# A change to a kernel

A Trainium2 kernel in raw Bass. Each change is traced through the code before it is run; then its result is given, and at the end why.

## The inputs

The reference program's inputs, by name, type and shape:

~~~text
L0_attn_x: float32 [2, 2048, 256]
L0_attn_Wq: float32 [3, 256, 256]
L0_attn_bq: float32 [3, 256]
L0_attn_Wk: float32 [3, 256, 256]
L0_attn_bk: float32 [3, 256]
L0_attn_Wv: float32 [3, 256, 256]
L0_attn_bv: float32 [3, 256]
L0_attn_Wo: float32 [3, 256, 256]
L0_attn_bo: float32 [3, 256]
L0_attn_omega: float32 [3, 16, 8]
L0_attn_ln1_g: float32 [3, 256]
L0_attn_ln1_b: float32 [3, 256]
L0_attn_ln2_g: float32 [3, 256]
L0_attn_ln2_b: float32 [3, 256]
L0_attn_W1: float32 [3, 256, 1024]
L0_attn_bf1: float32 [3, 1024]
L0_attn_W2: float32 [3, 1024, 256]
L0_attn_bf2: float32 [3, 256]
L0_ffn_wqkv: float32 [2, 256, 1536]
L0_ffn_q_scale: float32 [2, 64]
L0_ffn_k_scale: float32 [2, 64]
L0_ffn_wo: float32 [2, 512, 256]
L0_ffn_ln_g: float32 [2, 256]
L0_ffn_ln_b: float32 [2, 256]
L0_ffn_w1: float32 [2, 256, 1364]
L0_ffn_b1: float32 [2, 1364]
L0_ffn_w2: float32 [2, 682, 256]
L0_ffn_b2: float32 [2, 256]
L0_c: float32 [2, 256]
L0_wmod: float32 [256, 1536]
~~~

## The kernel

This version passes the check below. Parts that the changes do not touch are left out, as marked.

~~~python
from contextlib import ExitStack
import numpy as np
import concourse.bass as bass
from concourse import mybir
F = mybir.dt.float32
FR = mybir.dt.float32r
ALU = mybir.AluOpType
ACT = mybir.ActivationFunctionType
AX = mybir.AxisListType
NT, NC, D = 32, 8, 256
NG = 3 * NC
EPS = 1e-5
NEG = -1e30
HID = 682
SUB = 129
# ... lines 16 to 21 left out
def plan():
    o = []
    def weights(l, *names):
        for nm in names:
            o.extend(("wload", l, nm, p) for p in range(PIECE[nm]))
# ... lines 27 to 46 stand in the diff
        on_()
# ... lines 48 to 75 stand in the diff
        if g // NC < 2:
# ... lines 77 to 90 stand in the diff
        def weigh(t):
            j = t // 2
            if t % 2 == 0 and (4 * g + j) % 16:
                o.append(("inter", g, j))
            o.append(("sums", g, t))
# ... lines 96 to 107 stand in the diff
            if t == 5:
                o.append(("atl", g, 0))
            if t % 2 == 0 and (4 * g + t // 2) % 16 != 15:
                o.append(("state", g, t // 2))
            if t == 6:
                o.extend([("wo", g, 0), ("ln1", g, 0)])
            if t == 7:
                o.extend([("ln1n", g, 0), ("ln1g", g, 0)])
            if t in (2, 3, 6, 7):
                o.extend([("rec", g, t // 4, 2 * (t % 2)), ("rec", g, t // 4, 2 * (t % 2) + 1)])
# ... lines 118 to 123 stand in the diff
            o.extend(fill.pop(0))
        o.extend(pieces)
        weigh(7)
    def pieces_of(l, *names):
        return [[("wload", l, nm, p)] for nm in names for p in range(PIECE[nm])]
    o.extend([("consts",), ("cin",), ("pin", 0), ("pst", 0), ("pn", 0), ("mod",)])
    o.extend([("rows", 0)])
    weights(0, "wq", "wk")
# ... lines 132 to 138 stand in the diff
        nxt = g + 1 if g + 1 < NG else None
        ahead, later = [], []
        if l == 0 and c + 2 < NC:
            ahead = [[("pin", c + 2)], [("pst", c + 2)], [("pn", c + 2)], [("pm", c + 2)]]
        if g == 0:
            ahead += pieces_of(0, "w1", "w2")
        if c == NC - 1 and l < 2:
            ahead += pieces_of(l + 1, "wq", "wk", "wv")
            later = pieces_of(l + 1, "wo")
        if c == NC - 1 and l == 2:
            ahead += pieces_of(3, "wqkv")[:3]
# ... lines 150 to 160 stand in the diff
        for p in range(PIECE["wqkv"]):
            if not (l == 0 and p < 3):
                o.append(("wload", 3 + 2 * l, "wqkv", p))
        o.append(("rowsB", l))
# ... lines 165 to 176 left out
def attention(o, l):
    u0 = NT * l
    first, last = u0, u0 + NT - 1
    def has(u):
        return first <= u <= last
# ... lines 182 to 233 stand in the diff
    def turn(c):
        o.extend([("ft", l, c, 0), ("ft", l, c, 1)])
    norm(0)
    turn(0)
# ... lines 238 to 240 left out
        for hb in range(6):
# ... lines 242 to 253 left out
EVENTS = {
    "cin": ["cin"], "mod": ["mod_x", "mod_s", "mod_b", "mod_pe"], "mod2": ["mod2"],
    "rows": ["om"], "pst": ["p_ag", "p_rs"], "pn": ["p_n"], "pm": ["p_m0", "p_m1"],
    "xt": ["xt_pe", "xt_hi", "xt_lo"], "xb": ["xb"], "proj": ["proj_pe", "proj"], "feat": ["feat_pe", "feat"],
    "vp": ["vp_pe", "vp"], "kt": ["kt_pe", "kt"], "scan": ["scan", "qz"], "den": ["den_pe", "den"], "rec": ["rec"],
    "pairs": ["pairs_pe", "mask"], "sums": ["sums_pe"], "att": ["att", "at_hi"], "atl": ["at_lo"],
    "state": ["state_pe", "sbd"], "wo": ["wo_pe", "wo"],
# ... lines 261 to 269 stand in the diff
def events_of(kind, key):
    out = list(EVENTS.get(kind, ()))
    if kind == "fln":
        out = ["fln_ag", "fln_rs"] if len(key) == 1 else ["fs_ag", "fs_rs"]
    if kind == "up":
# ... lines 275 to 284 stand in the diff
def build(nc, ctx, ins, out):
    order = plan()
    count, nth = {}, {}
    staged = [tuple(key) for kind, *key in order if kind == "wload"]
# ... lines 289 to 294 left out
    S = {ev: ctx.enter_context(nc.semaphore("s_" + ev)) for ev in count}
    def on(ev, *key):
        return S[ev], nth[(ev, *key)]
# ... lines 298 to 303 left out
    TH, TL = sb("TH", [128, 2, 2, 4 * SUB], FR), sb("TL", [128, 2, 2, 4 * SUB], FR)
    R = sb("R", [128, 6, 512], FR)
    G = sb("G", [128, 25, 512])
# ... lines 307 to 346 left out
    REC = G[:, 24, :]
# ... lines 348 to 376 left out
    TAKES = {"xt": "xt_lo", "proj": "proj", "feat": "feat", "vp": "vp", "kt": "kt", "pairs": "mask", "den": "den",
             "wo": "wo", "ht": "ht_lo", "up": "relu",
             "bx": "bx_lo", "bq": "bq_a", "bkk": "bk_n", "bv": "bv", "bt": None, "bs": "sm_a", "bw": None,
             "bwo": "bwo",
             "ft": "ft_lo", "fgate": "gelu", "fup": "fgg"}
    ring, former, at = [4, 5, 6, 7], {}, 0
    for kind, *key in order:
        if kind == "phase":
# ... lines 385 to 398 stand in the diff
        return on(*held[(kind, *key)])
    def has_former(kind, *key):
        return held[(kind, *key)] is not None
# ... lines 402 to 442 left out
        for at, n, q, _ in w_src(ph, nm, p):
# ... lines 444 to 467 left out
    def wt(nm, a, n):
        o = REG[nm] + a
        return WH[:, o:o + n], WL[:, o:o + n]
# ... lines 471 to 474 left out
    def pair(ap):
        return ap.rearrange("p (t d) -> p t d", t=2)
# ... lines 477 to 507 left out
        lc, hb = divmod(n, 6)
# ... lines 509 to 513 left out
        if kind in ("pst", "ln1", "ln2", "fln"):
# ... lines 515 to 518 left out
    def walk(todo):
        for kind, *key in order:
            if kind in todo:
                todo[kind](*key)
    def tensor(e):
        def mm(o, l, r, start):
            return e.matmul(o, l, r, start=start, stop=True, skip_group_check=True)
        def mm3(o, l, r, start):
            mm(o, l[0], r[0], start)
            mm(o, l[0], r[1], False)
            return mm(o, l[1], r[0], False)
        def tr(o, i):
            return e.transpose(o, i, IDN)
        def turned(s, k, a, n):
            return TH[:, s, k, a:a + n], TL[:, s, k, a:a + n]
        def bank_free(*step):
            if has_former(*step):
                e.wait_ge(*given_back(*step))
# ... lines 537 to 539 left out
        def mod():
# ... lines 541 to 547 left out
        def xt(g, k):
# ... lines 549 to 558 left out
            i.then_inc(S["xt_pe"], 1)
        def proj(g, i):
            l, nm, m = g // NC, "wq" if i < 2 else "wk", i % 2
            if i == 0:
                e.wait_ge(*on("xt_lo", g, 1))
            if g % NC == 0:
                weights_ready(l, nm)
# ... lines 566 to 572 stand in the diff
            e.wait_ge(*on("proj", g, i))
            if g % NC == 0 and i == 0:
                e.wait_ge(*on("om", l))
            bank_free("feat", g, i)
            mm(P("feat", g, i), OM[:, l % 2, :], QF(i), True)
            mm(P("feat", g, i), HM, SQ(i), False).then_inc(S["feat_pe"], 1)
        def vp(g, i):
            if g % NC == 0:
                weights_ready(g // NC, "wv")
            bank_free("vp", g, i)
# ... lines 583 to 589 stand in the diff
            e.wait_ge(*on("feat", g, 3))
            bank_free("kt", g, i)
            p = P("kt", g, i)
# ... lines 593 to 596 left out
        def pairs(g, t):
            j, cols = t // 2, slice(128 * (t // 2), 128 * (t // 2) + 128)
# ... lines 599 to 608 left out
        def half_free(g, j):
            if j % 2 == 0:
                if g or j:
                    e.wait_ge(*on("att", *half_before(g, j // 2)))
# ... lines 613 to 634 left out
        def state(g, j):
            tile = 4 * g + j
            if j % 2 == 0:
                e.wait_ge(*on("kt", g, j // 2))
# ... lines 639 to 647 left out
        def den(g, i):
# ... lines 649 to 653 left out
        def wo(g, i):
            e.wait_ge(*on("at_lo", g, i))
            if g % NC == 0:
                weights_ready(g // NC, "wo")
            bank_free("wo", g, i)
# ... lines 659 to 665 stand in the diff
            e.wait_ge(*on("ln1g", g, i))
            bank_free("ht", g, i)
            for k in range(2):
                for j in range(2):
                    t = tr(pair(P("ht", g, i))[:, k, 128 * j:128 * j + 128], Z(g, i)[:, D * j + 128 * k:D * j + 128 * k + 128])
            t.then_inc(S["ht_pe"], 1)
        def up(g, hb):
            if hb == 0:
                e.wait_ge(*on("ht_lo", g, 1))
                if g % NC == 0:
# ... lines 676 to 682 stand in the diff
                if g:
                    e.wait_ge(*on("fin", g - 1, 1))
                if g % NC == 0:
# ... lines 686 to 692 left out
        def bx(u):
            l, t = divmod(u, NT)
            if t % 4 == 0:
                if l == 0:
                    e.wait_ge(*on("fm0", 2 * NC + t // 4, 0))
                    e.wait_ge(*on("fm1", 2 * NC + t // 4, 1))
                else:
                    e.wait_ge(*on("fe", 0, t // 4, 1))
            bank_free("bx", u)
            for k in range(2):
                i = tr(P("bx", u)[:, 128 * k:128 * k + 128], X[:, t, 128 * k:128 * k + 128])
            i.then_inc(S["bx_pe"], 1)
# ... lines 705 to 709 left out
        def bq(u):
            l, t = divmod(u, NT)
            e.wait_ge(*on("bx_lo", u))
            if t == 0:
                weights_ready(3 + 2 * l, "wqkv")
            bank_free("bq", u)
            qkv(P("bq", u), u, 0).then_inc(S["bq_pe"], 1)
        def bkk(u):
            bank_free("bkk", u)
            qkv(P("bkk", u), u, 512).then_inc(S["bk_pe"], 1)
        def bv(u):
            bank_free("bv", u)
            qkv(P("bv", u), u, 1024).then_inc(S["bv_pe"], 1)
        def bt(u, i):
            e.wait_ge(*(on("brot", u, i)))
            bank_free("bt", u, i)
            p = P("bt", u, i)
            for hp in range(4):
                t = tr(p[:, 128 * hp:128 * hp + 128], QS(i)[:, 128 * hp:128 * hp + 128])
# ... lines 729 to 736 stand in the diff
                hp = 128 * (2 * n + i)
                for kb in range(0 if u % 16 else 1, 2):
                    for par in range(2):
# ... lines 740 to 743 left out
            t.then_inc(S["bs_pe"], 1)
        def bw(u, q):
            e.wait_ge(*on("bp", u, q))
            bank_free("bw", u, q)
            p = P("bw", u, q)
            for i in range(2):
                for kb in range(0 if u % 16 else 1, 2):
                    a = 256 * i + 128 * kb
                    t = tr(p[:, a:a + 128], PR(q)[:, a:a + 128])
            t.then_inc(S["bw_pe"], 1)
        def bm(u, n):
            if n == 0:
                e.wait_ge(*on("bv", u))
                if u % NT:
                    e.wait_ge(*on("bo_v", u - 1))
# ... lines 759 to 767 left out
            t.then_inc(S["bm_pe"], 1)
        def bwo(u):
            l, t = divmod(u, NT)
            e.wait_ge(*on("bo_v", u))
            if t == 0:
                weights_ready(3 + 2 * l, "woB")
            bank_free("bwo", u)
            r = 2 * (u % 3)
            for i in range(4):
                t = mm3(P("bwo", u)[:, 0:256], (R[:, r, 128 * i:128 * i + 128], R[:, r + 1, 128 * i:128 * i + 128]),
                        wt("woB", 256 * i, 256), i == 0)
            t.then_inc(S["bwo_pe"], 1)
        def ft(l, c, k):
# ... lines 781 to 783 left out
                t = tr(P("ft", l, c, k)[:, 128 * j:128 * j + 128], tile_of(lambda i: ZS(c, i), j)[:, 128 * k:128 * k + 128])
            t.then_inc(S["ft_pe"], 1)
        def fgate(l, c, hb):
# ... lines 787 to 794 left out
        def fup(l, c, hb):
# ... lines 796 to 799 left out
        def fdn(l, c, hb):
            if hb == 0:
                if c >= 2:
                    e.wait_ge(*on("fe", l, c - 2, 1))
# ... lines 804 to 812 left out
        def phase(i):
            if i in (1, 3):
                e.wait_ge(*on("bwo", NT * (i // 2) + NT - 1))
                e.wait_ge(*on("bo_v", NT * (i // 2) + NT - 1))
            elif i == 0:
                e.wait_ge(*on("fin", NG - 1, 1))
                e.wait_ge(*on("sbd", NG - 1, 2))
                e.wait_ge(*on("att", NG - 1, 1))
            else:
                e.wait_ge(*on("fe", 0, NC - 1, 1))
# ... lines 823 to 826 left out
    def scalar(e):
# ... lines 828 to 832 left out
        def mod():
            e.wait_ge(s_c, 32)
            af(CT[:, 4:8], CT[:, 0:4], ACT.Exp, scale=-1.0).then_inc(S["mod_x"], 1)
        def turn_hi(step, key, slot, pe, hi):
# ... lines 837 to 847 stand in the diff
            if g % NC == 0 and i == 0:
                e.wait_ge(*rows_ready(l))
            if i < 2:
# ... lines 851 to 856 left out
            af(SQ(i), p, ACT.Square, bias=col).then_inc(S["proj"], 1)
        def feat(g, i):
# ... lines 859 to 864 left out
            if i < 2:
                af(FQ(m, 0), p, ACT.Exp, bias=BLN)
                af(FQ(m, 1), p, ACT.Exp, bias=BEV)
                af(FQ(m, 2), p, ACT.Exp, bias=BOD).then_inc(S["feat"], 1)
            else:
                af(FK(m), p, ACT.Exp, bias=BLN).then_inc(S["feat"], 1)
        def kt(g, i):
            e.wait_ge(*on("kt_pe", g, i))
            e.wait_ge(*on("feat_pe", g, 3))
            e.copy(QF(i), P("kt", g, i)).then_inc(S["kt"], 1)
        def den(g, i):
            e.wait_ge(*on("den_pe", g, i))
            if g or i:
                e.wait_ge(*on("at_lo", *half_before(g, i)))
# ... lines 879 to 901 stand in the diff
            if u % NT >= 3:
# ... lines 903 to 909 stand in the diff
            e.copy(QS(0), P("bq", u))
# ... lines 911 to 917 stand in the diff
            af(SQB(1), P("bkk", u), ACT.Square).then_inc(S["bk_a"], 1)
        def bl(u):
            s = SM[:, u % 4, :]
            e.wait_ge(*on("bk_s", u))
            own[0] += 1
# ... lines 923 to 941 stand in the diff
            e.wait_ge(*on("sm_v", u, q))
            if u % NT:
                e.wait_ge(*on("bw_pe", u - 1, q))
            for i in range(2):
                h = 4 * n + 2 * i + par
# ... lines 947 to 955 stand in the diff
            if u % 16:
                e.copy(PT(q), P("bw", u, q)).then_inc(S["bw_a"], 1)
            else:
                e.copy(pair(PT(q))[:, :, 128:256], pair(P("bw", u, q))[:, :, 128:256]).then_inc(S["bw_a"], 1)
        def bo(u):
            e.wait_ge(*on("bm_pe", u, 1))
            if u % NT >= 3:
                e.wait_ge(*on("bwo_pe", u - 3))
            e.copy(R[:, 2 * (u % 3), :], PS[:, 7, :]).then_inc(S["bo_a"], 1)
        def ft(l, c, k):
# ... lines 966 to 969 left out
        def fgate(l, c, hb):
# ... lines 971 to 976 left out
            af(GG(n), P("fgate", l, c, hb), ACT.Gelu, bias=BC[:, (l + 1) % 2, 8 + hb:9 + hb]).then_inc(S["gelu"], 1)
        def phase(i):
            if i in (1, 3):
                e.wait_ge(*on("bwo", NT * (i // 2) + NT - 1))
                e.wait_ge(*on("bo_v", NT * (i // 2) + NT - 1))
            elif i == 0:
                e.wait_ge(*on("fm0", NG - 1, 0))
                e.wait_ge(*on("fm1", NG - 1, 1))
# ... lines 985 to 992 stand in the diff
            own[0] += 1
            i.then_inc(own_v, 1)
# ... lines 995 to 997 left out
        def tt(o, a, b, op):
            return e.tensor_tensor(o, a, b, op)
# ... lines 1000 to 1047 left out
        def mod():
# ... lines 1049 to 1086 left out
        def pm(c):
# ... lines 1088 to 1090 left out
            n = mark(tt(pair(PB(1)), pair(PB(1)), bcast(MOD[:, b, D:2 * D], 2), ALU.mult))
            e.wait_ge(own_v, n)
            tt(xpair(c, 1), pair(PB(1)), bcast(MOD[:, b, 0:D], 2), ALU.add).then_inc(S["p_m1"], 1)
        def turn_lo(step, key, slot, hi, lo):
            e.wait_ge(*on(hi, *key))
# ... lines 1096 to 1106 stand in the diff
                e.wait_ge(s_ones, 1)
            if g % NC == 0 and i == 0:
                e.wait_ge(*rows_ready(l))
            e.wait_ge(*on("vp_pe", g, i))
# ... lines 1111 to 1116 left out
        def scan(g, m):
            e.wait_ge(*on("feat", g, 2 + m))
# ... lines 1119 to 1124 left out
        def rec(g, i, q):
            if q == 0:
                e.wait_ge(*on("den", g, i))
# ... lines 1128 to 1137 left out
        def att(g, i):
            e.wait_ge(*on("rec", g, i, 3))
            e.wait_ge(*on("sums_pe", g, 4 * i + 3))
            tt(REC, PS[:, 3, :], REC, ALU.mult).then_inc(S["att"], 1)
# ... lines 1142 to 1148 stand in the diff
            tt(SBD[:, new, :, :], pair(PS[:, 2, 0:256]), bcast(BM, 2), ALU.mult).then_inc(S["sbd"], 1)
        def wo(g, i):
            e.wait_ge(*on("wo_pe", g, i))
            e.wait_ge(*on("xb", g))
            if g >= 2 and i == 0:
                e.wait_ge(*on("zdone", g - 2, 1))
            tt(pair(Z(g, i)), pair(P("wo", g, i)), xpair(g % NC, i), ALU.add).then_inc(S["wo"], 1)
# ... lines 1156 to 1160 left out
        def ln1n(g, i):
            e.wait_ge(*on("ln1_rs", g, i))
            z = ztiles(g)[2 * i:2 * i + 2]
            scaled(z, z, mv("ln1", g, i)).then_inc(S["ln1n"], 1)
        def up(g, hb):
# ... lines 1166 to 1171 left out
            if low_half_on_vector(hb):
                e.wait_ge(*on("rh", g, hb))
                tt(R[:, r + 1, :], HF(n), R[:, r, :].bitcast(F), ALU.subtract).then_inc(S["lo_v"], 1)
        def fin(g, i):
            e.wait_ge(*on("dn_pe", g, 7))
            e.wait_ge(*on("hb2", g))
            tt(Z(g, i), PS[:, i, :], Z(g, i), ALU.add).then_inc(S["fin"], 1)
        def ln2(g):
            e.wait_ge(*on("fin", g, 1))
            stats(ztiles(g), ln_slot("ln2", (g,)), "ln2_ag")
        def ln2n(g):
            e.wait_ge(*on("ln2_rs", g))
            scaled(ztiles(g), ztiles(g), mv("ln2", g)).then_inc(S["ln2n"], 1)
        def fln(*key):
# ... lines 1186 to 1188 left out
                stats([[tile_of(PB, j)] for j in range(4)], ln_slot("fln", key), "fln_ag")
            else:
                l, c = key
                e.wait_ge(*on("bwo", NT * l + 4 * c + 3))
# ... lines 1193 to 1196 left out
        def fn(g):
            c = g % NC
            e.wait_ge(*on("fln_rs", g))
            scaled([[tile_of(PB, j)] for j in range(4)], [[X[:, 4 * c + j, :]] for j in range(4)], mv("fln", g)).then_inc(S["fn"], 1)
        def fm(g, i):
            if i == 0:
                return
            b, c = g % NC // 4, g % NC
            e.wait_ge(*on("fn", g))
# ... lines 1206 to 1212 stand in the diff
               TH[:, 0, :, a + 1:a + 129].bitcast(F), ALU.subtract)
            if u % NT >= 4:
                e.wait_ge(*on("bv_pe", u - 4))
            if u % 16 == 0:
                e.memset(TH[:, 0, 1, a:a + 1].bitcast(F), 0.0)
                e.memset(TL[:, 0, 1, a:a + 1].bitcast(F), 0.0).then_inc(S["bx_lo"], 1)
            else:
                b = SUB * ((u - 1) % 4) + 128
# ... lines 1221 to 1234 stand in the diff
            e.wait_ge(own_v, n)
            ts(s[:, 0:16], s[:, 0:16], 1e-24, None, ALU.max).then_inc(S["bk_s"], 1)
        def bn(u):
            s = SM[:, u % 4, :]
            y, t = s[:, 16:32], s[:, 32:48]
            e.wait_ge(*on("bl", u))
# ... lines 1241 to 1245 left out
            if u % NT:
                e.wait_ge(*on("bt_pe", u - 1, 1))
            e.wait_ge(own_v, n)
# ... lines 1249 to 1262 stand in the diff
            e.wait_ge(*on("bs_pe", u, n))
            for i in range(2):
                o = p[:, 256 * i + a0:256 * i + 256]
# ... lines 1266 to 1274 stand in the diff
            if u % 16:
# ... lines 1276 to 1282 stand in the diff
        def bol(u):
# ... lines 1284 to 1290 stand in the diff
        def fnn(l, c):
            e.wait_ge(*on("fs_rs", l, c))
            if c >= 2:
                e.wait_ge(*on("ft_pe", l, c - 2, 1))
            z = [tile_of(lambda i: ZS(c, i), j) for j in range(4)]
            scaled(shifted(c), [[a[:, 0:128], a[:, 128:256]] for a in z], mv("fln", l, c)).then_inc(S["fnn"], 1)
        def ft(l, c, k):
            turn_lo("ft", (l, c, k), c % 2, "ft_hi", "ft_lo")
        def fup(l, c, hb):
# ... lines 1300 to 1303 left out
            stt(GG(n), P("fup", l, c, hb), BC[:, (l + 1) % 2, hb:hb + 1], GG(n), ALU.add, ALU.mult).then_inc(S["fgg"], 1)
# ... lines 1305 to 1308 left out
            if low_half_on_vector(hb):
                e.wait_ge(*on("frh", l, c, hb))
                tt(R[:, r + 1, :], GG(n), R[:, r, :].bitcast(F), ALU.subtract).then_inc(S["flo_v"], 1)
        def fe(l, c, i):
            e.wait_ge(*on("fdn_pe", l, c, 5))
            e.wait_ge(*on("fxb", l, c))
            tt(xpair(c, i), pair(PS[:, 2 * (c % 2) + i, :]), xpair(c, i), ALU.add).then_inc(S["fe"], 1)
        def phase(i):
            if i in (1, 3):
                e.wait_ge(*on("bwo", NT * (i // 2) + NT - 1))
                e.wait_ge(*on("bwo_pe", NT * (i // 2) + NT - 1))
            elif i == 0:
                e.wait_ge(*on("fm0", NG - 1, 0))
                e.wait_ge(*on("fm1", NG - 1, 1))
                e.wait_ge(s_const[3], 16)
                e.wait_ge(s_xp, 16 * 2 * NC)
            else:
                e.wait_ge(*on("fe", 0, NC - 1, 1))
# ... lines 1327 to 1334 stand in the diff
        def mark(i):
            own[0] += 1
            i.then_inc(own_p, 1)
            return own[0]
        def tt(o, a, b, op):
            return e.tensor_tensor(o, a, b, op)
# ... lines 1341 to 1348 left out
        def rowsB(l):
# ... lines 1350 to 1352 left out
            else:
                e.wait_ge(*on("relu", NG - 1, 7))
# ... lines 1355 to 1363 left out
        def rsqrt(kind, key, ag, rs, tiles=4):
# ... lines 1365 to 1375 left out
        def pm(c):
# ... lines 1377 to 1381 left out
            tt(xpair(c, 0), pair(PB(0)), bcast(MOD[:, b, 0:D], 2), ALU.add).then_inc(S["p_m0"], 1)
        def xb(g):
            l = g // NC
            e.wait_ge(*on("xt_pe", g, 1))
# ... lines 1386 to 1389 left out
            t.then_inc(S["xb"], 1)
# ... lines 1391 to 1399 left out
        def ln1g(g, i):
            L = g // NC % 2
            e.wait_ge(*on("ln1n", g, i))
            gain(pair(Z(g, i)), BB[:, L, 2, :], BB[:, L, 3, :]).then_inc(S["ln1g"], 1)
        def hb2(g):
# ... lines 1405 to 1407 left out
            t.then_inc(S["hb2"], 1)
        def up(g, hb):
# ... lines 1410 to 1414 left out
            tt(R[:, r + 1, :], HF(n), R[:, r, :].bitcast(F), ALU.subtract).then_inc(S["lo_p"], 1)
        def ln2(g):
            rsqrt("ln2", (g,), "ln2_ag", "ln2_rs")
        def ln2g(g, i):
            L = g // NC % 2
            q = pair(Z(g, i))
            e.wait_ge(*on("ln2n", g))
# ... lines 1422 to 1424 left out
        def fx(g, i):
            L, b = g // NC % 2, g % NC // 4
            q, o = pair(Z(g, i)), pair(PB(i))
            e.wait_ge(*on("ln2n", g))
# ... lines 1429 to 1435 left out
        def fln(*key):
# ... lines 1437 to 1440 left out
        def fm(g, i):
# ... lines 1442 to 1444 left out
            e.wait_ge(*on("fn", g))
            gain(xpair(c, 0), MOD[:, b, 4 * D:5 * D], MOD[:, b, 3 * D:4 * D]).then_inc(S["fm0"], 1)
        def btab(u):
# ... lines 1448 to 1451 left out
            tt(t, t, QSB[:, u // NT, :], ALU.mult).then_inc(S["tab"], 1)
        def brot(u, i):
            q, o, T0 = heads(QS(i)), heads(T2(i)), 128 * i
            e.wait_ge(*(on("bk_n", u) if i else on("bq_a", u)))
            e.wait_ge(*on("tab", u))
            tt(o[:, :, 0:32], q[:, :, 32:64], bcast(TB[:, u % 3, T0 + 64:T0 + 96], 8), ALU.mult)
            n = mark(tt(o[:, :, 32:64], q[:, :, 0:32], bcast(TB[:, u % 3, T0 + 96:T0 + 128], 8), ALU.mult))
            e.wait_ge(*(on("bk_v", u) if i else on("bq_v", u)))
            e.wait_ge(own_p, n)
            tt(QS(i), SQB(i), T2(i), ALU.add).then_inc(S["brot"], 1)
        def bp(u, q):
            s, h, a0 = SM[:, u % 4, :], 4 * (q // 2) + q % 2, 0 if u % 16 else 128
            p = pair(PR(q))[:, :, a0:256]
            e.wait_ge(*on("rden", u, q))
            tt(p, p, s[:, 56 + h:59 + h:2].unsqueeze(2).broadcast_to([128, 2, 256 - a0]), ALU.mult).then_inc(S["bp"], 1)
        def fg(l, c, i):
# ... lines 1468 to 1470 left out
            e.wait_ge(*on("fnn", l, c))
            gain(pair(ZS(c, i)), BB[:, L, 0, :], BB[:, L, 1, :]).then_inc(S["fg"], 1)
        def fxb(l, c):
            e.wait_ge(*on("fnn", l, c))
# ... lines 1475 to 1477 left out
        def fup(l, c, hb):
# ... lines 1479 to 1483 left out
            tt(R[:, r + 1, :], GG(n), R[:, r, :].bitcast(F), ALU.subtract).then_inc(S["flo_p"], 1)
        def fo(l, c, i):
            b, q, o = c // 4, xpair(c, i), pair(XO(c, i))
            e.wait_ge(*on("fe", l, c, i))
# ... lines 1488 to 1491 left out
        def phase(i):
            if i in (1, 3):
                e.wait_ge(*on("bwo", NT * (i // 2) + NT - 1))
            elif i == 0:
                e.wait_ge(*on("fm0", NG - 1, 0))
                e.wait_ge(*on("fm1", NG - 1, 1))
                e.wait_ge(s_xp, 16 * 2 * NC)
            else:
                e.wait_ge(*on("fe", 0, NC - 1, 1))
# ... lines 1501 to 1503 left out
    def sync(e):
# ... lines 1505 to 1520 left out
        def pin(c):
# ... lines 1522 to 1524 left out
            for i in range(2):
                e.dma_start(pair(PB(i)), x_d[4 * c + 2 * i:4 * c + 2 * i + 2].rearrange("t p d -> p t d")).then_inc(s_xin, 16)
        def rows(l):
# ... lines 1528 to 1533 left out
            for i, nb in enumerate(("bv", "bo", "ln1_g", "ln1_b", "ln2_g", "ln2_b", "bf2")):
                e.dma_start(BB[:, l % 2, i, :], ins["L0_attn_" + nb][l:l + 1, :].broadcast_to([128, D])).then_inc(s, 16)
# ... lines 1536 to 1542 left out
        def rowsB(l):
            s, L = s_rowsB[l], (l + 1) % 2
            e.wait_ge(s_bz, l + 1)
            e.wait_ge(*(on("zdone", NG - 1, 1) if l else on("zdone", 2 * NC - 1, 1)))
            if l == 0:
                e.wait_ge(*on("sums_pe", NG - 1, 7))
                e.wait_ge(*on("state_pe", NG - 1, 2))
# ... lines 1550 to 1553 left out
            for i, nm in enumerate(("ln_g", "ln_b", "b2")):
                e.dma_start(BB[:, L, i, :], ins["L0_ffn_" + nm][l:l + 1, :].broadcast_to([128, D])).then_inc(s, 16)
# ... lines 1556 to 1573 left out
        def xl(g):
# ... lines 1575 to 1578 left out
            else:
                e.wait_ge(s_xp, 32 * c)
                e.wait_ge(*on("fn", g - 1))
            for i in range(2):
                e.dma_start(pair(PB(i)), x_d[4 * c + 2 * i:4 * c + 2 * i + 2].rearrange("t p d -> p t d")).then_inc(s_xin, 16)
# ... lines 1584 to 1588 left out
        def btab(u):
# ... lines 1590 to 1595 left out
        def bwo(u):
            l, t = divmod(u, NT)
            b, r = divmod(t, 16)
            e.wait_ge(*on("bwo", u))
            e.dma_start(xs_d[l][b, 1 + 128 * r:129 + 128 * r, :], X[:, t, 128:256]).then_inc(s_xs[t // 4], 16)
# ... lines 1601 to 1621 left out
        def phase(i):
# ... lines 1623 to 1641 left out
    def _(e):
        tensor(e)
    @block.scalar
    def _(e):
        scalar(e)
    @block.vector
    def _(e):
        vector(e)
    @block.gpsimd
    def _(e):
        gpsimd(e)
    @block.sync
    def _(e):
# ... lines 1655 to 1665 left out
    before = np.where(i[None, :] >= i[:, None], 0.0, NEG).astype(f)
# ... lines 1667 to 1696 left out
~~~

## The check

Each version is built for the chip and then run in the instruction-level simulator with its race detector on. The run must end, and the outputs must be finite and agree with the reference within bounds. A version can fail by a data race, a semaphore race, a deadlock, NaN or inf, wrong values, a read of memory that it has not written, or a refusal by the build. The simulator fills memory that was never written with NaN and refuses most reads of bytes that still belong to an earlier tile. The race detector takes semaphore waits and drains, with what follows from them, as order. Queue order serves between TensorE's matmuls and transposes, except in the row-tile case below; on another engine it does not order a compute instruction's write after an earlier compute instruction's read, whatever the distance. It also counts as data races, when nothing orders them, two engines on one PSUM bank and 32-partition quadrant, reads included; two matmuls from different row tiles of one tiling mode into one bank and quadrant; and two Pool instructions in which different Q7 cores both read or both write the same 16 partitions, the cores being counted from each operand's start partition. A wait on an engine's compute instruction covers its earlier compute instructions. Most reads of SBUF or PSUM bytes last written under another tensor's name are refused, padding included.

## Change 1, to the kernel above

~~~diff
--- before.py
+++ after.py
@@ -27,20 +27,17 @@
     def prologue(c):
         o.extend([("pin", c), ("pst", c), ("pn", c), ("pm", c)])
     def front(g):
-        return [[("proj", g, 0)], [("proj", g, 1)], [("feat", g, 0)], [("proj", g, 2)], [("feat", g, 1), ("proj", g, 3)],
+        return [[("proj", g, 0)], [("proj", g, 1)], [("feat", g, 0)], [("proj", g, 2)], [("feat", g, 1)], [("proj", g, 3)],
                 [("feat", g, 2), ("vp", g, 0), ("scan", g, 0)], [("feat", g, 3), ("vp", g, 1), ("scan", g, 1)]]
     def tail(g, last, nxt, fill):
         fill = list(fill)
         ahead = front(nxt) if nxt is not None else []
-        def on_(n=1):
-            for _ in range(n):
-                if ahead:
-                    o.extend(ahead.pop(0))
+        def on_():
+            if ahead:
+                o.extend(ahead.pop(0))
         def more():
             if fill:
                 o.extend(fill.pop(0))
-        if nxt is not None:
-            o.append(("xb", nxt))
         on_()
         if g is not None:
             o.append(("atl", g, 1))
@@ -48,28 +45,25 @@
         if g is not None:
             o.extend([("wo", g, 1), ("ln1", g, 1)])
         on_()
+        if g is not None:
+            o.extend([("ln1n", g, 1), ("ln1g", g, 1)])
         if last is not None:
             o.extend([("fin", last, 0), ("fin", last, 1)])
-        if g is not None:
-            o.extend([("ln1n", g, 1), ("ln1g", g, 1)])
         on_()
         more()
+        on_()
+        on_()
         if last is not None:
             o.append(("ln2", last))
-        on_()
-        if last is not None:
-            o.append(("ln2n", last))
-        on_()
         more()
         on_()
         if g is not None:
             o.extend([("ht", g, 0), ("ht", g, 1)])
+        on_()
+        if last is not None:
+            o.append(("ln2n", last))
         if nxt is not None:
             o.extend([("kt", nxt, 0), ("kt", nxt, 1)])
-        if g is not None:
-            o.append(("hb2", g))
-        if last is not None:
-            second_norm(last)
         while fill:
             more()
     def second_norm(g):
@@ -77,14 +71,14 @@
             o.extend([("ln2g", g, 0), ("ln2g", g, 1)])
         else:
             o.extend([("xl", g), ("fx", g, 0), ("fx", g, 1), ("xst", g), ("fln", g), ("fn", g), ("fm", g, 0), ("fm", g, 1)])
-    def units(g, ffn, nxt, fill):
+    def units(g, ffn, last, nxt, fill):
         fill = list(fill)
         pieces = []
         if ffn is not None:
-            pieces = [("up", ffn, 0), ("up", ffn, 1)]
-            for hb in range(2, 8):
-                pieces += [("dn", ffn, hb - 2), ("up", ffn, hb)]
-            pieces += [("dn", ffn, 6), ("dn", ffn, 7)]
+            pieces = [("up", ffn, 0), ("up", ffn, 1), ("up", ffn, 2)]
+            for hb in range(3, 8):
+                pieces += [("dn", ffn, hb - 3), ("up", ffn, hb)]
+            pieces += [("dn", ffn, 5), ("dn", ffn, 6), ("dn", ffn, 7)]
         def piece():
             if pieces:
                 o.append(pieces.pop(0))
@@ -96,12 +90,16 @@
             if t % 4 == 3:
                 o.append(("att", g, t // 4))
         if g is None:
+            if last is not None:
+                second_norm(last)
+            if ffn is not None:
+                o.append(("hb2", ffn))
             o.extend(pieces)
             return
         for t in range(8):
             o.append(("pairs", g, t))
             if t == 7 and nxt is not None:
-                o.extend([("xt", nxt, 0), ("xt", nxt, 1)])
+                o.extend([("xt", nxt, 0), ("xt", nxt, 1), ("xb", nxt)])
             piece()
             if t in (1, 5):
                 o.append(("den", g, t // 4))
@@ -118,6 +116,10 @@
             piece()
             if t:
                 weigh(t - 1)
+            if t == 2 and last is not None:
+                second_norm(last)
+            if t == 5 and ffn is not None:
+                o.append(("hb2", ffn))
             if t % 2 and fill:
                 o.extend(fill.pop(0))
         while fill:
@@ -132,7 +134,7 @@
     o.extend([("pm", 0), ("mod2",), ("pin", 1), ("pst", 1), ("pn", 1), ("pm", 1)])
     weights(0, "wv")
     o.append(("rows", 1))
-    o.extend([("xt", 0, 0), ("xt", 0, 1)])
+    o.extend([("xt", 0, 0), ("xt", 0, 1), ("xb", 0)])
     tail(None, None, 0, [pieces_of(0, "wo")[0]])
     for g in range(NG):
         l, c = divmod(g, NC)
@@ -150,11 +152,11 @@
         if g and c == 0:
             w = pieces_of(l, "w1", "w2")
             later = [sum(w[:4], []), sum(w[4:], [])]
-        if c == 0 and l == 1:
+        if c == 1 and l == 1:
             later += [[("rows", 2)]]
-        units(g, g - 1 if g else None, nxt, ahead)
+        units(g, g - 1 if g else None, g - 2 if g > 1 else None, nxt, ahead)
         tail(g, g - 1 if g else None, nxt, later)
-    units(None, NG - 1, None, [])
+    units(None, NG - 1, NG - 2, None, [])
     o.extend([("fin", NG - 1, 0), ("fin", NG - 1, 1), ("ln2", NG - 1), ("ln2n", NG - 1)])
     second_norm(NG - 1)
     for l in range(2):
@@ -182,52 +184,73 @@
     def put(u, *step):
         if has(u):
             o.append((step[0], u) + step[1:])
-    put(first, "bx")
-    put(first + 1, "bx")
-    put(first + 2, "bx")
-    for u in (first, first + 1):
-        put(u, "btab")
-        put(u, "bq")
-        put(u, "brot", 0)
-        put(u, "bkk")
-        put(u, "bl")
-        put(u, "bn")
-        put(u, "brot", 1)
-        put(u, "bv")
-        put(u, "bt", 0)
-        if u == first:
-            put(u, "bt", 1)
-    for u in range(first, last + 3):
+    def turn(u):
+        put(u, "bx")
+        put(u, "bxa")
+        put(u, "bxl")
+    def project(u):
+        for step in ("btab", "bq", "bqa", "bqv", ("brot", 0), "bkk", "bka", "bkv", "bl", "bn", ("brot", 1), "bv", "bva",
+                     ("bt", 0), "bqt"):
+            put(u, *(step if isinstance(step, tuple) else (step,)))
+    for u in range(first, first + 3):
+        turn(u)
+    project(first)
+    put(first, "bt", 1)
+    put(first, "bkt")
+    project(first + 1)
+    for u in range(first, last + 2):
+        put(u + 2, "btab")
         put(u, "bs", 0)
-        put(u, "sm", 0)
-        put(u, "sm", 1)
         put(u + 1, "bt", 1)
-        put(u + 2, "btab")
         put(u + 2, "bq")
+        put(u - 1, "bw", 2)
+        put(u - 1, "bw", 3)
+        put(u, "bs", 1)
+        put(u + 2, "bkk")
+        put(u - 1, "bm", 1)
+        put(u + 2, "bv")
+        put(u + 3, "bx")
+        put(u, "bw", 0)
+        put(u, "bw", 1)
+        put(u - 1, "bwo")
+        put(u + 2, "bt", 0)
+        put(u, "bm", 0)
+        put(u + 1, "bkt")
+        put(u, "se", 0)
+        put(u - 1, "bwa", 3)
+        put(u + 2, "bqa")
+        put(u, "se", 1)
+        put(u - 1, "bo")
+        put(u + 2, "bka")
+        put(u, "se", 2)
+        put(u + 2, "bl")
+        put(u + 2, "bva")
+        put(u + 3, "bxa")
+        put(u, "bwa", 1)
+        put(u, "se", 3)
+        put(u, "sx", 0)
+        put(u, "sx", 1)
+        put(u - 1, "bwv", 2)
+        put(u, "rp", 0)
+        put(u, "sx", 2)
+        put(u + 2, "bqv")
+        put(u, "rp", 1)
+        put(u, "sx", 3)
+        put(u - 1, "bol")
+        put(u + 2, "bkv")
+        put(u, "bwv", 0)
+        put(u + 2, "bn")
+        put(u, "rp", 2)
+        put(u + 2, "bqt")
+        put(u - 1, "bwx")
+        put(u + 3, "bxl")
+        put(u, "rp", 3)
         put(u, "bp", 0)
-        put(u - 1, "bw", 2)
-        put(u, "bs", 1)
-        put(u, "sm", 2)
+        put(u + 2, "brot", 0)
         put(u, "bp", 1)
-        put(u + 2, "brot", 0)
-        put(u + 2, "bkk")
-        put(u + 2, "bl")
-        put(u - 1, "bw", 3)
-        put(u, "sm", 3)
-        put(u - 1, "bm", 1)
-        put(u + 2, "bn")
-        put(u + 2, "bv")
-        put(u - 1, "bo")
-        put(u + 3, "bx")
         put(u, "bp", 2)
         put(u + 2, "brot", 1)
-        put(u, "bw", 0)
-        put(u - 1, "bol")
-        put(u, "bw", 1)
-        put(u + 2, "bt", 0)
         put(u, "bp", 3)
-        put(u, "bm", 0)
-        put(u - 1, "bwo")
 def hidden(o, l):
     def norm(c):
         o.extend([("fs", l, c), ("fln", l, c), ("fnn", l, c), ("fg", l, c, 0), ("fg", l, c, 1), ("fxb", l, c)])
@@ -261,9 +284,11 @@
     "ln1": ["ln1_ag", "ln1_rs"], "ln1n": ["ln1n"], "ln1g": ["ln1g"], "ht": ["ht_pe", "ht_hi", "ht_lo"], "hb2": ["hb2"],
     "up": ["up_pe", "relu", "rh"], "dn": ["dn_pe"], "fin": ["fin"], "ln2": ["ln2_ag", "ln2_rs"], "ln2n": ["ln2n"],
     "ln2g": ["zdone"], "fx": ["zdone"], "fln": ["fln_ag", "fln_rs"], "fn": ["fn"],
-    "bx": ["bx_pe", "bx_hi", "bx_lo"], "btab": ["tab"], "bq": ["bq_pe", "bq_a", "bq_v"],
-    "bkk": ["bk_pe", "bk_a", "bk_s"], "bl": ["bl"], "bn": ["bk_n", "bk_v"], "brot": ["brot"], "bv": ["bv_pe", "bv"], "bs": ["bs_pe"], "sm": ["sm_v", "sm_a"],
-    "bp": ["rden", "bp"], "bm": ["bm_pe"], "bo": ["bo_a"], "bol": ["bo_v"], "bwo": ["bwo_pe", "bwo"],
+    "bx": ["bx_pe"], "bxa": ["bx_hi"], "bxl": ["bx_lo"], "btab": ["tab"], "bq": ["bq_pe"],
+    "bqa": ["bq_a"], "bqv": ["bq_v"], "brot": ["brot"], "bkk": ["bk_pe"], "bka": ["bk_a"], "bkv": ["bk_s"], "bl": ["bl"],
+    "bn": ["bk_n", "bk_v"], "bv": ["bv_pe"], "bva": ["bv"], "bt": ["bt_pe"], "bqt": ["bt_q"], "bkt": ["bt_k"],
+    "bs": ["bs_pe"], "sx": ["sm_v"], "se": ["sm_a"], "rp": ["rden"], "bp": ["bp"], "bw": ["bw_pe"], "bwa": ["bw_a"],
+    "bwv": ["bw_v"], "bm": ["bm_pe"], "bo": ["bo_a"], "bol": ["bo_v"], "bwo": ["bwo_pe"], "bwx": ["bwo"],
     "fg": ["fg"], "fxb": ["fxb"], "fnn": ["fnn"], "ft": ["ft_pe", "ft_hi", "ft_lo"],
     "fgate": ["fgate_pe", "gelu"], "fup": ["fup_pe", "fgg", "frh"], "fdn": ["fdn_pe"], "fe": ["fe"], "fo": ["fo"],
 }
@@ -275,10 +300,6 @@
         out.append("lo_v" if low_half_on_vector(key[1]) else "lo_p")
     if kind == "fup":
         out.append("flo_v" if low_half_on_vector(key[2]) else "flo_p")
-    if kind == "bt":
-        out = ["bt_pe", "bt_k" if key[1] else "bt_q"]
-    if kind == "bw":
-        out = ["bw_pe", "bw_a" if key[1] % 2 else "bw_v"]
     if kind == "fm":
         out.append("fm1" if key[1] else "fm0")
     return out
@@ -385,14 +406,14 @@
             ring, at = ([4, 5, 6, 7], 0) if key[0] in (1, 3) else ([0, 1, 2, 3, 4, 5, 6], 0)
         if kind not in TAKES:
             continue
-        taken = TAKES[kind] or events_of(kind, key)[1]
+        taken = TAKES[kind] or ("bt_" + "qk"[key[1]] if kind == "bt" else "bw_" + "va"[key[1] % 2])
         for q in ((0, 1) if kind in ("pairs", "bs") else (None,)):
             b = ring[at % len(ring)]
             at += 1
             place = (kind, *key) if q is None else (kind, *key, q)
             bank[place] = b
             held[place] = former.get(b)
-            former[b] = (taken, key[0], 2 * key[1] + q) if kind == "bs" else (taken, *key)
+            former[b] = (taken, key[0], 2 * key[1] + q) if kind == "bs" else (taken, key[0]) if kind == "bt" else (taken, *key)
     def P(kind, *key):
         return PS[:, bank[(kind, *key)], :]
     def given_back(kind, *key):
@@ -566,7 +587,7 @@
             bank_free("proj", g, i)
             for k in range(2):
                 t = mm3(P("proj", g, i), [a[:, 256 * k + 128 * m:256 * k + 128 * m + 128] for a in wt(nm, 0, 512)],
-                        turned(0, k, 0, 512), k == 0)
+                        turned(g % 2, k, 0, 512), k == 0)
             t.then_inc(S["proj_pe"], 1)
         def feat(g, i):
             l = g // NC
@@ -583,7 +604,7 @@
             p = P("vp", g, i)
             for j in range(2):
                 for k in range(2):
-                    t = mm3(p[:, D * j:D * j + D], turned(0, k, 128 * (2 * i + j), 128),
+                    t = mm3(p[:, D * j:D * j + D], turned(g % 2, k, 128 * (2 * i + j), 128),
                             [a[:, 256 * k:256 * k + 256] for a in wt("wv", 0, 512)], j == 0 and k == 0)
             t.then_inc(S["vp_pe"], 1)
         def kt(g, i):
@@ -659,7 +680,7 @@
             p = P("wo", g, i)
             for j in range(2):
                 for k in range(2):
-                    t = mm3(p[:, D * j:D * j + D], turned(1, k, 128 * (2 * i + j), 128),
+                    t = mm3(p[:, D * j:D * j + D], turned(g % 2, k, 128 * (2 * i + j), 128),
                             [a[:, 256 * k:256 * k + 256] for a in wt("wo", 0, 512)], j == 0 and k == 0)
             t.then_inc(S["wo_pe"], 1)
         def ht(g, i):
@@ -676,7 +697,7 @@
                     weights_ready(g // NC, "w1")
             bank_free("up", g, hb)
             for k in range(2):
-                t = mm3(P("up", g, hb), wt("w1", 1024 * k + 128 * hb, 128), turned(0, k, 0, 512), k == 0)
+                t = mm3(P("up", g, hb), wt("w1", 1024 * k + 128 * hb, 128), turned(g % 2, k, 0, 512), k == 0)
             t.then_inc(S["up_pe"], 1)
         def dn(g, hb):
             if hb == 0:
@@ -729,8 +750,8 @@
             t.then_inc(S["bt_pe"], 1)
         def bs(u, n):
             if n == 0:
-                e.wait_ge(*on("bt_q", u, 0))
-                e.wait_ge(*on("bt_k", u, 1))
+                e.wait_ge(*on("bt_q", u))
+                e.wait_ge(*on("bt_k", u))
             for par in range(2):
                 bank_free("bs", u, n, par)
             for i in range(2):
@@ -837,11 +858,9 @@
             return e.copy(TH[:, slot, key[-1], 0:512], P(step, *key)).then_inc(S[hi], 1)
         def xt(g, k):
             e.wait_ge(*on("xt_pe", g, k))
-            if g and k == 0:
-                e.wait_ge(*on("vp_pe", g - 1, 1))
-                if g > 1:
-                    e.wait_ge(*on("up_pe", g - 2, 7))
-            turn_hi("xt", (g, k), 0, "xt_pe", "xt_hi")
+            if g > 1 and k == 0:
+                e.wait_ge(*on("up_pe", g - 2, 7))
+            turn_hi("xt", (g, k), g % 2, "xt_pe", "xt_hi")
         def proj(g, i):
             l = g // NC
             e.wait_ge(*on("proj_pe", g, i))
@@ -879,23 +898,20 @@
             af(REC, P("den", g, i), ACT.Identity, bias=BEPS).then_inc(S["den"], 1)
         def att(g, i):
             e.wait_ge(*on("att", g, i))
-            if g:
-                e.wait_ge(*on("wo_pe", g - 1, i))
-            e.copy(TH[:, 1, :, 256 * i:256 * i + 256], pair(REC)).then_inc(S["at_hi"], 1)
+            if i == 0:
+                e.wait_ge(*on("vp_pe", g, 1))
+            e.copy(TH[:, g % 2, :, 256 * i:256 * i + 256], pair(REC)).then_inc(S["at_hi"], 1)
         def ht(g, i):
             e.wait_ge(*on("ht_pe", g, i))
-            if i == 0:
-                if g:
-                    e.wait_ge(*on("up_pe", g - 1, 7))
-                e.wait_ge(*on("vp_pe", min(g + 1, NG - 1), 1))
-            e.copy(TH[:, 0, :, 256 * i:256 * i + 256], pair(P("ht", g, i))).then_inc(S["ht_hi"], 1)
+            e.wait_ge(*on("wo_pe", g, 1))
+            e.copy(TH[:, g % 2, :, 256 * i:256 * i + 256], pair(P("ht", g, i))).then_inc(S["ht_hi"], 1)
         def up(g, hb):
             n = n_hb(g, hb)
             e.wait_ge(*on("up_pe", g, hb))
             if n >= 2:
                 e.wait_ge(*lo_event(*hb_at(n - 2)))
             af(HF(n), P("up", g, hb), ACT.Relu, bias=BC[:, g // NC % 2, 4 + hb:5 + hb]).then_inc(S["relu"], 1)
-        def bx(u):
+        def bxa(u):
             e.wait_ge(*on("bx_pe", u))
             if u % NT >= 4:
                 e.wait_ge(*on("bv_pe", u - 4))
@@ -903,7 +919,7 @@
                 e.wait_ge(*on("bx_lo", u - 3))
             a = 1 + SUB * (u % 4)
             e.copy(TH[:, 0, :, a:a + 128], P("bx", u)[:, 0:256].rearrange("p (k n) -> p k n", k=2)).then_inc(S["bx_hi"], 1)
-        def bq(u):
+        def bqa(u):
             e.wait_ge(*on("bq_pe", u))
             if u % NT:
                 e.wait_ge(*on("bt_pe", u - 1, 0))
@@ -911,7 +927,7 @@
             if u % NT:
                 e.wait_ge(*on("brot", u - 1, 0))
             af(SQB(0), P("bq", u), ACT.Square).then_inc(S["bq_a"], 1)
-        def bkk(u):
+        def bka(u):
             e.wait_ge(*on("bk_pe", u))
             if u % NT:
                 e.wait_ge(*on("brot", u - 1, 1))
@@ -923,19 +939,17 @@
             af(s[:, 16:32], s[:, 0:16], ACT.Ln).then_inc(own_a, 1)
             e.wait_ge(own_a, own[0])
             af(s[:, 16:32], s[:, 16:32], ACT.Exp, scale=-0.5).then_inc(S["bl"], 1)
-        def bv(u):
+        def bva(u):
             e.wait_ge(*on("bv_pe", u))
             if u % NT >= 3:
                 e.wait_ge(*on("bm_pe", u - 3, 1))
             e.copy(VB(u), P("bv", u)).then_inc(S["bv"], 1)
-        def bt(u, i):
-            if i == 0:
-                return
+        def bkt(u):
             e.wait_ge(*on("bt_pe", u, 1))
             if u % NT >= 2:
                 e.wait_ge(*on("bs_pe", u - 2, 1))
             e.copy(KT(u), P("bt", u, 1)).then_inc(S["bt_k"], 1)
-        def sm(u, q):
+        def se(u, q):
             n, par = divmod(q, 2)
             a0 = 0 if u % 16 else 128
             s, p = SM[:, u % 4, :], P("bs", u, n, par)
@@ -947,9 +961,7 @@
                 t = af(PR(q)[:, 256 * i + a0:256 * i + 256], p[:, 256 * i + a0:256 * i + 256], ACT.Exp,
                        bias=s[:, 40 + h:41 + h], scale=s[:, 16 + h:17 + h], acc=s[:, 48 + h:49 + h])
             t.then_inc(S["sm_a"], 1)
-        def bw(u, q):
-            if q % 2 == 0:
-                return
+        def bwa(u, q):
             e.wait_ge(*on("bw_pe", u, q))
             if u % NT:
                 e.wait_ge(*on("bm_pe", u - 1, q // 2))
@@ -985,8 +997,10 @@
                 e.wait_ge(s_xp, 16 * 2 * NC)
             else:
                 e.wait_ge(*on("fe", 0, NC - 1, 1))
-        walk({"mod": mod, "xt": xt, "proj": proj, "feat": feat, "kt": kt, "den": den, "att": att, "ht": ht, "up": up, "bx": bx, "bq": bq,
-              "bkk": bkk, "bl": bl, "bv": bv, "bt": bt, "sm": sm, "bw": bw, "bo": bo, "ft": ft, "fgate": fgate, "phase": phase})
+            if i in (0, 2):
+                e.preload_act_table_set("natural_log_exp_and_others")
+        walk({"mod": mod, "xt": xt, "proj": proj, "feat": feat, "kt": kt, "den": den, "att": att, "ht": ht, "up": up, "bxa": bxa,
+              "bqa": bqa, "bka": bka, "bl": bl, "bva": bva, "bkt": bkt, "se": se, "bwa": bwa, "bo": bo, "ft": ft, "fgate": fgate, "phase": phase})
     def vector(e):
         own = [0]
         def mark(i):
@@ -1096,11 +1110,11 @@
             k = key[-1]
             tt(TL[:, slot, k, 0:512], P(step, *key), TH[:, slot, k, 0:512].bitcast(F), ALU.subtract).then_inc(S[lo], 1)
         def xt(g, k):
-            turn_lo("xt", (g, k), 0, "xt_hi", "xt_lo")
+            turn_lo("xt", (g, k), g % 2, "xt_hi", "xt_lo")
         def ht(g, i):
             e.wait_ge(*on("ht_hi", g, i))
             cols = slice(256 * i, 256 * i + 256)
-            tt(TL[:, 0, :, cols], pair(P("ht", g, i)), TH[:, 0, :, cols].bitcast(F), ALU.subtract).then_inc(S["ht_lo"], 1)
+            tt(TL[:, g % 2, :, cols], pair(P("ht", g, i)), TH[:, g % 2, :, cols].bitcast(F), ALU.subtract).then_inc(S["ht_lo"], 1)
         def vp(g, i):
             l = g // NC
             if g == 0 and i == 0:
@@ -1142,7 +1156,7 @@
         def atl(g, i):
             e.wait_ge(*on("at_hi", g, i))
             cols = slice(256 * i, 256 * i + 256)
-            tt(TL[:, 1, :, cols], pair(REC), TH[:, 1, :, cols].bitcast(F), ALU.subtract).then_inc(S["at_lo"], 1)
+            tt(TL[:, g % 2, :, cols], pair(REC), TH[:, g % 2, :, cols].bitcast(F), ALU.subtract).then_inc(S["at_lo"], 1)
         def state(g, j):
             new = (4 * g + j + 1) % 2
             e.wait_ge(*on("state_pe", g, j))
@@ -1206,7 +1220,7 @@
             n = mark(tt(xpair(c, i), xpair(c, i), bcast(MOD[:, b, 4 * D:5 * D], 2), ALU.mult))
             e.wait_ge(own_v, n)
             tt(xpair(c, i), xpair(c, i), bcast(MOD[:, b, 3 * D:4 * D], 2), ALU.add).then_inc(S["fm1"], 1)
-        def bx(u):
+        def bxl(u):
             a = SUB * (u % 4)
             e.wait_ge(*on("bx_hi", u))
             tt(TL[:, 0, :, a + 1:a + 129], P("bx", u)[:, 0:256].rearrange("p (k n) -> p k n", k=2),
@@ -1221,14 +1235,14 @@
                 e.wait_ge(*on("bx_lo", u - 1))
                 e.tensor_copy(TH[:, 0, 1, a:a + 1], TH[:, 0, 1, b:b + 1].bitcast(F))
                 e.tensor_copy(TL[:, 0, 1, a:a + 1], TL[:, 0, 1, b:b + 1].bitcast(F)).then_inc(S["bx_lo"], 1)
-        def bq(u):
+        def bqv(u):
             s = SM[:, u % 4, :]
             e.wait_ge(*on("bq_a", u))
             n = mark(e.tensor_reduce(s[:, 0:8], heads(SQB(0)), AX.X, ALU.add))
             e.wait_ge(*on("tab", u))
             e.wait_ge(own_v, n)
             tt(heads(SQB(0)), heads(QS(0)), bcast(TB[:, u % 3, 0:64], 8), ALU.mult).then_inc(S["bq_v"], 1)
-        def bkk(u):
+        def bkv(u):
             s = SM[:, u % 4, :]
             e.wait_ge(*on("bk_a", u))
             n = mark(e.tensor_reduce(s[:, 8:16], heads(SQB(1)), AX.X, ALU.add))
@@ -1249,14 +1263,12 @@
             tt(heads(QS(1)), heads(P("bkk", u)), inner(s[:, 24:32], 64), ALU.mult).then_inc(S["bk_n"], 1)
             e.wait_ge(*on("bk_n", u))
             tt(heads(SQB(1)), heads(QS(1)), bcast(TB[:, u % 3, 128:192], 8), ALU.mult).then_inc(S["bk_v"], 1)
-        def bt(u, i):
-            if i:
-                return
+        def bqt(u):
             e.wait_ge(*on("bt_pe", u, 0))
             if u % NT >= 2:
                 e.wait_ge(*on("bs_pe", u - 2, 1))
             e.tensor_copy(QT(u), P("bt", u, 0)).then_inc(S["bt_q"], 1)
-        def sm(u, q):
+        def sx(u, q):
             n, par = divmod(q, 2)
             a0, h = 0 if u % 16 else 128, 4 * n + par
             s, p = SM[:, u % 4, :], P("bs", u, n, par)
@@ -1266,9 +1278,7 @@
                 k = mark(e.tensor_tensor_reduce(o, o, MSK[:, a0:256], 1.0, NEG, ALU.add, ALU.max, s[:, 32 + h + 2 * i:33 + h + 2 * i]))
             e.wait_ge(own_v, k)
             stt(s[:, 40 + h:43 + h:2], s[:, 32 + h:35 + h:2], -1.0, s[:, 16 + h:19 + h:2], ALU.mult, ALU.mult).then_inc(S["sm_v"], 1)
-        def bw(u, q):
-            if q % 2:
-                return
+        def bwv(u, q):
             e.wait_ge(*on("bw_pe", u, q))
             if u % NT:
                 e.wait_ge(*on("bm_pe", u - 1, q // 2))
@@ -1276,7 +1286,7 @@
                 e.tensor_copy(PT(q), P("bw", u, q)).then_inc(S["bw_v"], 1)
             else:
                 e.tensor_copy(pair(PT(q))[:, :, 128:256], pair(P("bw", u, q))[:, :, 128:256]).then_inc(S["bw_v"], 1)
-        def bp(u, q):
+        def rp(u, q):
             s, h = SM[:, u % 4, :], 4 * (q // 2) + q % 2
             e.wait_ge(*on("sm_a", u, q))
             e.reciprocal(s[:, 56 + h:59 + h:2], s[:, 48 + h:51 + h:2]).then_inc(S["rden"], 1)
@@ -1284,7 +1294,7 @@
             r = 2 * (u % 3)
             e.wait_ge(*on("bo_a", u))
             tt(R[:, r + 1, :], PS[:, 7, :], R[:, r, :].bitcast(F), ALU.subtract).then_inc(S["bo_v"], 1)
-        def bwo(u):
+        def bwx(u):
             t = u % NT
             e.wait_ge(*on("bwo_pe", u))
             tt(X[:, t, :], P("bwo", u)[:, 0:256], X[:, t, :], ALU.add).then_inc(S["bwo"], 1)
@@ -1327,8 +1337,8 @@
                 e.wait_ge(*on("fdn_pe", 0, NC - 1, 5))
         walk({"consts": consts, "wload": wload, "mod": mod, "mod2": mod2, "pst": pst, "pn": pn, "pm": pm, "xt": xt,
               "ht": ht, "vp": vp, "scan": scan, "rec": rec, "pairs": pairs, "att": att, "atl": atl, "state": state, "wo": wo, "ln1": ln1, "ln1n": ln1n, "up": up,
-              "fin": fin, "ln2": ln2, "ln2n": ln2n, "fln": fln, "fn": fn, "fm": fm, "bx": bx, "bq": bq, "bkk": bkk, "bn": bn,
-              "bt": bt, "sm": sm, "bw": bw, "bp": bp, "bol": bol, "bwo": bwo, "fnn": fnn, "ft": ft, "fup": fup, "fe": fe,
+              "fin": fin, "ln2": ln2, "ln2n": ln2n, "fln": fln, "fn": fn, "fm": fm, "bxl": bxl, "bqv": bqv, "bkv": bkv, "bn": bn,
+              "bqt": bqt, "sx": sx, "bwv": bwv, "rp": rp, "bol": bol, "bwx": bwx, "fnn": fnn, "ft": ft, "fup": fup, "fe": fe,
               "phase": phase})
     def gpsimd(e):
         own = [0]
~~~

### Trace

1. Hunks in order.
- `front`, `tail`: `proj 3` becomes its own item; `fin`, `ln2n`, `ht`, `hb2`, `second_norm`, `xb` move.
- `units`: `dn` lags `up` by three; `second_norm(g-2)` at t==2, `hb2(ffn)` at t==5, `xb` after `xt`.
- `rows(2)` moves from c==0 to c==1.
- `attention`: steps split per engine and reordered (bx/bxa/bxl, bqa, bqv, se, sx, rp, bwa, bwv, bwx, bqt, bkt).
- EVENTS and `TAKES`: same events, new owners; `bt_q`, `bt_k` keyed by u alone.
- TH/TL slot: xt, at and ht of group g all use slot `g % 2`; waits in `xt`, `att`, `ht` change.
- Scalar `phase` gains `preload_act_table_set`; walk tables are renamed.

2. `on_()` calls in `tail`: start, the unchanged second one, after `wo`, after `fin`, two after the first `more()`, one after the second, one after `ht`. That is 8, and `front` has 8 items, so `feat 3`/`vp 1`/`scan 1` are out before `kt`, which needs `feat_pe(g,3)`. It closes.

3. TH slot, even g, by hand. `xt(g)` writes TH 0:512 after `up_pe(g-2,7)`. Does that cover the slot's earlier users? `up(g-2)` waits `ht_lo(g-2,1)`, so vector's TH read and TL write precede it. For g=0 and 1 the slots are fresh. `att(g,0)` overwrites columns 0:256 after `vp_pe(g,1)`; `proj` waited `xt_lo(g,1)` and precedes `vp` on the PE queue, where matmuls complete in order by the Trainium skill's TensorE page. `att(g,1)` inherits the scalar wait.

4. TL: `atl` waits `at_hi`, issued after the scalar's `vp_pe` wait, so its TL write follows the PE reads. `ht` waits `wo_pe(g,1)`, and `wo` waited `at_lo` for both halves, so vector's read of TH in `atl` is done. `ht_lo` waits `ht_hi`. `proj`, `vp`, `wo` and `up` all read `turned(g % 2, ...)`. The removed waits on `vp_pe(g+1,1)` and `wo_pe(g-1,i)` belonged to slots now in the other half. No hole.

5. Could `xt(nxt)` wait for a later step? In `units(g)`, nxt = g+1 needs `up_pe(g-1,7)`. Pieces: up 0-2, five dn/up pairs, dn 5-7, 16 in all; up 7 is index 12. Two calls per t give 14 issued before t=7's `xt`. The wait is met by an earlier step.

6. `dn` lag. R has 6 rows, three pairs. up 0,1,2 fill them; up 3 follows dn 0. `HF` stays guarded by `lo_event(n-2)`. The `rh` wait is in left-out lines; a three-pair reuse is satisfied by dn(hb-3) standing just before up(hb).

7. `hb2`, `second_norm`. `fin(g)` waits `hb2(g)`; `fin(22)` is in tail(23), `hb2(22)` in units(23) at t=5. Vector `wo(g,0)` at t=6 waits `zdone(g-2,1)`, whose step is at t=2. `ln2n(g-2)` was in tail(g-1). units(None) emits `second_norm(22)` and `hb2(23)` first. Z(g) is overwritten only by `wo(g+2)`, behind `zdone(g)`. All are earlier steps.

8. `rows(2)` overwrites BB half 0, last read by `second_norm(7)`, now in units(9). tail(9) is the new place (c==1, l==1), after it. `rowsB` waits `zdone(15)`, still earlier. `xb(16)` in units(15) finds the step already issued.

9. `xb`: Pool waits `xt_pe(g,1)` before changing X, and vector `wo` waits `xb`. Earlier placement puts it directly after `xt`. Closed.

10. Attention keys. `bt` bank: former `("bt_q" or "bt_k", u)`, matching `bqt(u)` and `bkt(u)`. `bw`: `"va"[q % 2]` gives `bw_v` for q 0,2 and `bw_a` for 1,3; the plan emits `bwv` for 2,0 and `bwa` for 3,1. `bs` former `sm_a` keyed (u,q) matches `se`. `bwx` supplies `bwo`. One engine increments each, in increasing order.

11. Deadlock, since PE now runs ahead within one trip. PE order: bs0, bt(u+1,1), bq(u+2), bw(u-1,2), bw(u-1,3), bs1, bkk, bm(u-1,1), bv, bx(u+3), bw0, bw1, bwo(u-1), bt(u+2,0), bm(u,0).
- bm(u-1,1) needs `bwa(u-1,3)`, after bkt(u+1) and se0, and `bwv(u-1,2)`, after sx0 and sx1: only bs0 and bt are needed.
- bw1 needs bp1, after brot(u+2,0), which needs bqa and bqv; bqv follows sx2, which needs bs1.
- bwo(u-1) needs bol, after bo, after bm(u-1,1).
- bm(u,0) needs bwa(u,1), after se2, bl, bva, bxa; these need bkk, bv and bx, all issued.

12. Banks, ring 0-6, 15 takes per trip, each waiting on the take seven before. bs1's second bank waits se0; bkk waits se1; bv waits bkt; bx waits bqa; bw0 waits bwv2; bw1 waits bwa3; bwo waits se2; bt(u+2,0) waits se3. se3 follows bwa(u,1), which needs bw1, issued two steps earlier: met. The first seven wait on the previous trip. First trip (12 takes): bt0 waits se2. Trip last-2 (14 takes): bwo waits bwa3, bt0 waits se2. Trip last-1: bw0 waits se0, bwo waits bkt. No cycle appears.

13. Last trip: `range(first, last + 2)` ends at u = last+1, whose u-1 steps emit bw 2, 3, bwa 3, bwv 2, bm 1, bwo, bo, bol and bwx of `last`. Nothing is dropped.

14. Races from the reorder. `se` keeps its `bw_pe(u-1,q)` wait before writing PR. SM slot u%4: `bl(u+2)` overwrites the scales of u-2, read by `se(u-2)`; `bk_s(u+2)` comes from vector after rp(u-2) waited `sm_a`. `bxa` waits `bv_pe(u-4)` and `bx_lo(u-3)`, the halo read. PT: `bm_pe(u-1, q//2)`. Bank 7: `bo_a`, then `bo_v`, then the next bm. QS and SQB waits are unchanged. Each PSUM bank passes ACT to DVE by event.

15. `preload_act_table_set` adds a table load with no tensor operand; the ScalarE page lists a set of that name with exp and ln. Whether the builder accepts the call is not visible.

16. No fault follows from the printed lines. The riskiest new access is `att` overwriting the xt columns in its own slot, closed by `e.wait_ge(*on("vp_pe", g, 1))`; next is bt(u+2,0) waiting for se3. The forecast is a pass, with residual doubt over left-out waits for R and the statistics slots.

Verdict before the run: it passes the check (chance of passing: 77 in 100).

### Result

The version passed the check.

## Why change 1 passed

A near version deadlocked:

~~~text
DeadlockException: Deadlock detected!
simulate(): machine quiescent with 9 timeline(s) still parked — deadlock:
  Core 0: PL waits for SP, SP waits for DVE, DVE waits for PL.
  Core 0: PL is stuck at I-38225 (TensorTensor, kernel.py:1350): s_tab_in0 (Sem231) is 16 and must be >= 32. SP I-40490 (DMACopy, kernel.py:1605) would add 16, but comes 2 instructions after I-40487, where SP is stuck; 20 more instructions would add to it.
  Core 0: SP is stuck at I-40487 (DMACopy, kernel.py:1610): s_bwo (Sem197) is 0 and must be >= 1. DVE I-31296 (TensorTensor, kernel.py:1013) would add 1, but comes 22 instructions after I-31261, where DVE is stuck; 63 more instructions would add to it.
[cut]
~~~

From that version to this one:

~~~diff
--- before.py
+++ after.py
@@ -200,4 +200,5 @@
     project(first + 1)
     for u in range(first, last + 2):
+        put(u + 2, "btab")
         put(u, "bs", 0)
         put(u + 1, "bt", 1)
@@ -225,7 +226,7 @@
         put(u + 2, "bl")
         put(u + 2, "bva")
+        put(u + 3, "bxa")
         put(u, "bwa", 1)
         put(u, "se", 3)
-        put(u + 3, "bxa")
         put(u, "sx", 0)
         put(u, "sx", 1)
@@ -245,5 +246,4 @@
         put(u + 3, "bxl")
         put(u, "rp", 3)
-        put(u + 2, "btab")
         put(u, "bp", 0)
         put(u + 2, "brot", 0)
~~~

The place most easily broken is the attention pipeline's table load, which links three queues. Vector's `bqv(u+2)` has `e.wait_ge(*on("tab", u))` and stands before `bwx(u-1)`. Pool's `btab` gives `tab` and needs the load from sync's `btab`. Sync's `bwo(u-1)` waits `on("bwo", u)`, which only `bwx` increments.

What keeps it right is `put(u + 2, "btab")` at the head of the trip, ahead of `put(u - 1, "bwo")`. Sync then issues the load before it blocks on the store.

The near version placed that step after `put(u, "rp", 3)`, behind `bwo(u-1)` on sync. Its message fits trip u = 1, the first with a store. SP waits for `s_bwo` to reach 1, that is `bwx(0)`. PL needs `s_tab_in0` at 32 and has 16, likely for `btab(3)`, the second load into that slot. DVE is likely held in `bqv(3)` on `tab`, ahead of `bwx(0)`. The part of the message shown prints the SP, DVE, PL cycle but not DVE's semaphore.

The deciding rule comes from code and message: each queue follows the plan's order, so a wait must not depend on a step queued behind it. The slot reuse in TH and TL is closed by `vp_pe(g, 1)`, `wo_pe(g, 1)` and `up_pe(g - 2, 7)`.

The trace in hindsight. The forecast was right. Steps 3 to 5 closed the slot risk and steps 11 and 12 the PE and bank risk. But step 11 reached `brot` and `bqv` without their `tab` wait, and neither step followed sync's queue, so "No cycle appears" did not cover the cycle that broke the near version.

Step 11, "only bs0 and bt are needed", is false: `bwa` and `bwv` also wait on `bw_pe(u-1,3)` and `bw_pe(u-1,2)`, both earlier on PE.

Step 7, "overwritten only by `wo(g+2)`", is false: `ln1n(g)`, `ln1g(g)`, `fin(g)` and `ln2n(g)` also write Z(g).

Step 14, "Each PSUM bank passes ACT to DVE by event", is false: a `bs` bank goes the other way, since `sx` on vector changes it first and `se` on scalar waits `sm_v`. The event orders it all the same.

Step 6 rested on the left-out `rh` wait and step 15 on an unseen builder call. The pass settles both in the simulator; the chip was not run.

To carry over. When per-engine steps of a software pipeline are reordered, follow each semaphore chain through the DMA-issuing queue too: a load that feeds a later stage must be queued before a store whose wait depends on an instruction behind that stage.
